# A change to a kernel

A Trainium2 kernel in raw Bass. Each change is traced through the code before it is run; then its result is given, and at the end why.

## The inputs

From the reference program:

~~~python
kernel_name = 'mk_xattn_seq_d4_seqx_r8_132c3b'
~~~

The reference program's inputs, by name, type and shape:

~~~text
x: float32 [16, 56, 256]
ctx_1024: float32 [16, 1500, 128]
pos_1xS: int32 [1, 56]
mask_BxS_ik0: int32 [16, 56]
mask_BxS2_bk0: bool [16, 1500]
L0_xattn_ln_in_w: float32 [256]
L0_xattn_ln_post_attn_w: float32 [256]
L0_xattn_ln_post_cross_w: float32 [256]
L0_xattn_v_qkv: float32 [256, 768]
L0_xattn_l_qkv: float32 [256, 768]
L0_xattn_v_dense: float32 [256, 256]
L0_xattn_l_dense: float32 [256, 256]
L0_xattn_cq_w: float32 [256, 128]
L0_xattn_ckv_w: float32 [128, 256]
L0_xattn_cdense_w: float32 [128, 256]
L0_xattn_v_gate: float32 [256, 688]
L0_xattn_v_up: float32 [256, 688]
L0_xattn_v_down: float32 [688, 256]
L0_xattn_l_gate: float32 [256, 688]
L0_xattn_l_up: float32 [256, 688]
L0_xattn_l_down: float32 [688, 256]
L1_xattn_W_mem: float32 [256, 128]
L1_xattn_W_gate: float32 [256, 512]
L1_xattn_b_gate: float32 [256]
L1_xattn_norm_w: float32 [256]
L2_xattn_ln_q_g: float32 [256]
L2_xattn_ln_q_b: float32 [256]
L2_xattn_Wq: float32 [256, 1024]
L2_xattn_Wkv: float32 [128, 2048]
L2_xattn_Wo: float32 [1024, 256]
L2_xattn_attn_gate: float32 [1]
L2_xattn_ln_ff_g: float32 [256]
L2_xattn_ln_ff_b: float32 [256]
L2_xattn_W1: float32 [256, 1024]
L2_xattn_W2: float32 [1024, 256]
L2_xattn_ff_gate: float32 [1]
L3_xattn_ln_q_g: float32 [256]
L3_xattn_ln_q_b: float32 [256]
L3_xattn_Wq: float32 [256, 1024]
L3_xattn_Wkv: float32 [128, 2048]
L3_xattn_Wo: float32 [1024, 256]
L3_xattn_attn_gate: float32 [1]
L3_xattn_ln_ff_g: float32 [256]
L3_xattn_ln_ff_b: float32 [256]
L3_xattn_W1: float32 [256, 1024]
L3_xattn_W2: float32 [1024, 256]
L3_xattn_ff_gate: float32 [1]
~~~

## The kernel

This version passes the check below. Parts that the changes do not touch are left out, as marked.

~~~python
from contextlib import ExitStack
import numpy as np
import concourse.bass as bass
from concourse import mybir
F32 = mybir.dt.float32
BF16 = mybir.dt.bfloat16
F16 = mybir.dt.float16
I32 = mybir.dt.int32
U8 = mybir.dt.uint8
ALU = mybir.AluOpType
ACT = mybir.ActivationFunctionType
AX_X = mybir.AxisListType.X
P = 128
B, S, D = 16, 56, 256
# ... lines 15 to 75 left out
    earlier = (b[:, None] < b[None, :]).astype(np.float32)
# ... lines 77 to 148 left out
def build(nc, a, out):
    ctx = ExitStack()
    with ctx:
# ... lines 152 to 162 left out
        psum = ctx.enter_context(nc.psum_tensor("psum", [P, 8, 512], F32))
        bank = [psum[:, i, :] for i in range(8)]
# ... lines 165 to 221 left out
        z_v = [t.rearrange("p (t c) -> p t c", t=NT) for t in
               (ctxN_all[:, :], WA[:, 0:NT * C])]
# ... lines 224 to 271 left out
        w_gu = WB[:, 0:5504].rearrange("p (x k m) -> p x k m", x=4, k=KD)
        w_down = WB[:, 5504:8576].rearrange("p (x k m) -> p x k m", x=2, k=MT)
        x_w1 = WB[:, 0:2048].rearrange("p (k m) -> p k m", k=KD)
        x_w2 = WB[:, 2048:4096].rearrange("p (k m) -> p k m", k=FF // P)
        maskf = R[:, 10800:10800 + NK]
        masku = R[:, 12400:12400 + NK // 4].bitcast(U8)
        ints = R[:, 12800:12800 + T].bitcast(I32)
        posi = R[:, 13700:13700 + S].bitcast(I32)
        masktu = R[:, 13900:13900 + B * NT // 4].bitcast(U8)
        masktf = R[:, 13960:13960 + B * NT]
        posf, onehot = R[:, 13760:13760 + S], R[:, 13820:13820 + S]
        QS = R[:, 0:7168].bitcast(F16).rearrange("p (g b n) -> p g b n", b=B, g=QG)
        KS = R[:, 7168:7168 + 4 * NK].bitcast(F16).rearrange("p (s g k) -> p s g k", s=2, g=QG)
        rows = R[:, :].rearrange("p (b h s) -> p b h s", b=B, h=HEADS)
        hv = R[:, 0:MT * T].rearrange("p (m t) -> p m t", m=MT)
        hl = R[:, MT * T:2 * MT * T].rearrange("p (m t) -> p m t", m=MT)
        hid = R[:, 0:(FF // P) * T].rearrange("p (m t) -> p m t", m=FF // P)
        def vector(name, k, l=None):
            return vec[:, VECTORS.index(name), k:k + 1]
        def xvec(which, k, l):
            i = VECTORS.index(f"L{l + 2}_xattn_ln_q_g") + which
            return vec[:, i, k:k + 1]
        def wait_alone(eng, name, value):
            eng.wait_ge(sem(name), value)
            eng.sem_inc(sem("waits_alone"), 1)
        def wait_at(eng, name, value):
            if isinstance(value, int):
                eng.wait_ge(sem(name), value)
            else:
                wait_alone(eng, name, value)
        def emptied(eng, tag):
            n, bk, engine, count, old = ev.at[tag]
            eng.wait_ge(sem("emptied_" + engine), count)
        def take(eng, tag):
            n, bk, engine, count, old = ev.at[tag]
            eng.wait_ge(sem("acc_ready"), n + 1)
            return bank[bk]
        FOURS = 2 * NT // 4
        LANDED = 16 * 2
        CFG = {"x1": dict(pairs=1, rows=P, walks=HB, masked=False)}
        for c in CFG.values():
            c["rounds"] = (c["pairs"] + 3) // 4
            c["per"] = min(4, c["pairs"])
        def entry(eng, col, hi, lo=0):
            return eng.value_load(table[0:1, bass.ds(col, 1)], min_val=lo, max_val=hi)
        def word_of(eng, x, b, l, total):
            if not CFG[x]["masked"]:
                return None, b * CHUNKS, None, None
            word = entry(eng, T_WORD + b, 2 ** (W_FIRST + 2) - 1, 1)
            s, spar = (((word >> w) & (2 * CHUNKS * B - 1)) for w in (W_S, W_SPAR))
            return (word & (2 * CHUNKS - 1)).with_bounds(min_val=1, max_val=CHUNKS), l * total + s, spar, (word >> W_FIRST) & (CHUNKS - 1)
        def walk(eng, x, b, p, l, total, first, main, tail, between):
            if not CFG[x]["masked"]:
                main(b, p, b * CHUNKS, None, None)
                between()
                tail(b, p, b * CHUNKS, None)
                return (b + 1) * CHUNKS
            word = word_of(eng, x, b, l, total)
            n, base = word[0], word[1]
            main(b, p, base, 0, word)
            with eng.If(n > 1):
                with eng.Fori(1, n) as i:
                    tail(b, p, base + i - 1, i - 1)
                    first(b, p, base + i, i, word)
                    main(b, p, base + i, i, word)
            between()
            tail(b, p, base + n - 1, n - 1)
            return base + n
        def over_walks(eng, N, begin, attend):
            begin(0, 0)
            attend(0, 0, False, True)
            with eng.Fori(0, N // 2 - 1) as i:
                attend(2 * i + 1, 1, True, True)
                attend(2 * i + 2, 0, True, True)
            attend(N - 1, 1, True, False)
        def ahead(b, t):
            if b == 0 and t < 2:
                at = (2 * t + 2, 2 * t + 3)
            else:
                at = (4 + t,)
# ... lines 352 to 358 stand in the diff
        SUMS = NT - 3
        ADDED = NT - SUMS
        KR = 3 * GR + QG
        HALF = HEADS * S // 2
        PARTS = 2 * KT
        EXTRA = 49
        def over_batches(eng, step):
            with eng.Fori(0, B // SLOTS - 1) as i:
                for s in range(SLOTS):
                    step(SLOTS * i + s, s, True, True, True, True)
            for s in range(SLOTS):
                step(B - SLOTS + s, s, s < 3, s < 2, s < 1, True)
        def chunk_word(eng, b):
            word = entry(eng, T_WORD + b, 2 ** (W_FIRST + 2) - 1, 1)
            n = (word & (2 * CHUNKS - 1)).with_bounds(min_val=1, max_val=CHUNKS)
            before = (word >> W_MORE) & (2 ** (W_FIRST - W_MORE) - 1)
            return n, before, (word >> W_FIRST) & (CHUNKS - 1)
        def walks(eng, more, step):
            with eng.If(more < 1):
                for b in range(B):
                    step(b, b % SLOTS, b < B - 1, b < B - 2, b < B - 3, False)
            with eng.If(more > 0):
                over_batches(eng, step)
        def over_extras(eng, l, b, more, body):
            n, before, _ = chunk_word(eng, b)
            with eng.If(n > 1):
                with eng.Fori(1, n) as i:
                    x = l * more + before + i - 1
                    body(x, i)
        def extra_step(eng, x, k):
            wait_alone(eng, "x2_extra", x * EXTRA + k + 1)
        SETUP_AT = 2
        block = ctx.enter_context(nc.Block())
        @block.sync
        def _(sp):
            def load(dst, src, name):
                sp.dma_start(dst, src).then_inc(sem(name), 16)
            load(ints[:, :], a["token_types"], "masks_in")
            load(posi[0:S, :], a["positions"], "masks_in")
            load(masku[0:B, :].bitcast(I32), a["mask"], "masks_in")
            load(masktu[0:TK, :].bitcast(I32), a["maskT"], "masks_in")
            load(const[:, :], a["const"], "const_in")
            load(vec[:, :, :], a["vectors"], "const_in")
            load(gates[:, :], a["gates"], "const_in")
            load(X[:, :, :], a["xT"].rearrange("(k p) t -> p k t", p=P), "x_in")
            load(w_qkv[:, 0], a["v_qkv"].rearrange("(k p) m -> p k m", p=P), "qkv_in")
            load(w_qkv[:, 1], a["l_qkv"].rearrange("(k p) m -> p k m", p=P), "qkv_in")
            load(w_dense[:, 0], a["v_dense"].rearrange("(k p) m -> p k m", p=P), "att_in")
            load(w_dense[:, 1], a["l_dense"].rearrange("(k p) m -> p k m", p=P), "att_in")
            load(w_cq, a["cq"].rearrange("(k p) m -> p k m", p=P), "att_in")
            load(w_ck, a["ck"], "att_in")
            load(w_cv, a["cv"], "att_in")
            load(w_cd, a["cdense"], "att_in")
            for x, n in enumerate(("v_gate", "l_gate", "v_up", "l_up")):
                load(w_gu[:, x], a[n].rearrange("(k p) m -> p k m", p=P), "mlp_in")
            full = (MT - 1) * P
            for x, n in enumerate(("v_down", "l_down")):
                load(w_down[:, x, 0:MT - 1], a[n][0:full, :].rearrange("(k p) m -> p k m", p=P), "mlp_in")
                load(w_down[0:MR, x, MT - 1], a[n][full:MLP, :], "mlp_in")
            def chunk(b, c, slot, name):
                load(ctxT[slot][:, :], a["ctxT"][:, bass.ds(b * NK + c * CK, CK)], name)
                load(ctxN[slot][0:TK, :, :].rearrange("p t c -> p (t c)"),
                     a["ctx"][bass.ds((b * CHUNKS + c) * TK, TK), :], name)
            def z_context(b):
                load(z_ctx[b % 2], a["ctxT"][:, b * NK:(b + 1) * NK], f"z_ctx{b % 2}")
            def stack_keys(b):
                sp.wait_ge(sem("z_kl"), PIECES * (b + 1))
                for g in range(QG):
                    for j, src in enumerate((z_kh[b % 2], z_kh[b % 2], z_kl[b % 2])):
                        load(KS[j * GR:(j + 1) * GR, b % 2, g, :], src[g * GR:(g + 1) * GR, :], f"z_stack{b % 2}")
            z_context(0)
            z_context(1)
            sp.wait_ge(sem("sa_out"), HB + 1)
            sp.wait_ge(sem("table_parts"), 1)
            load(bias_rows[:, :], biasb[0:B, :], "bias_kept")
            load(KS[3 * GR:KR].rearrange("p s g k -> p (s g k)"), a["shift"], "z_shift_rows")
            stack_keys(0)
            sp.wait_ge(sem("z_high"), 1)
            sp.wait_ge(sem("z_low"), 1)
            for g in range(QG):
# ... lines 439 to 443 left out
                    sp.wait_ge(sem("z_v"), PIECES * (b + 1))
# ... lines 445 to 664 left out
        def _(act):
# ... lines 666 to 765 left out
                act.wait_ge(sem("z_v"), PIECES * b + c + 1)
# ... lines 767 to 770 left out
                    .then_inc(sem("z_values"), 1)
            def exps(b, t):
# ... lines 773 to 777 left out
                elif b > 0 and t < SUMS - 7:
                    act.wait_ge(sem("z_pv"), g - 3)
                    act.wait_ge(sem("z_sums"), SUMS * (b - 1) + 8 + t)
                elif b > 0:
# ... lines 782 to 805 left out
            for b in range(B):
                for t in range(NT):
# ... lines 808 to 817 left out
                    elif b + 1 < B:
# ... lines 819 to 962 left out
        def _(dve):
# ... lines 964 to 1335 left out
            for l in range(2):
# ... lines 1337 to 1367 left out
                def batch(b, s, nxt, nxt2, nxt3, several):
                    p = s % 2
                    for j in range(PAIRS):
                        if nxt and several:
                            maximum(b + 1, 1 - p, j)
                        elif nxt:
# ... lines 1374 to 1431 left out
        def _(pe):
# ... lines 1433 to 1553 left out
            def keys(b, c, side, bk=7):
# ... lines 1555 to 1557 left out
                        pe.wait_ge(sem("z_values"), PIECES * b)
                elif side == 0 and b > 0:
# ... lines 1560 to 1566 left out
            def values(b, c, side, bk=7):
# ... lines 1568 to 1571 left out
                elif side == 0 and b > 0:
                    pe.wait_ge(sem("z_values"), PIECES * b + c)
# ... lines 1574 to 1576 left out
                                   start=True, stop=True)
                if side == 1:
                    mm.then_inc(sem("z_v"), 1)
            def unit(b, k, lo=4):
                c, i = k // QG, k % QG
                if i == 0:
                    pe.wait_ge(sem("z_kh"), PIECES * b + c + 1)
                if b > 0:
                    pe.wait_ge(sem("z_unit_used"), UNITS * b + k)
                elif k > 2:
                    pe.wait_ge(sem("z_unit_used"), k - 2)
                for j in range(2):
                    g = 2 * (i // 2) + j
                    at = slice(g * GR, (g + 1) * GR)
                    mm = pe.matmul(bank[lo + j][0:PR, 0:PC],
                                   z_dh[at, b, 2 * (i % 2):2 * (i % 2) + 2, :].rearrange("p h s -> p (h s)"),
                                   z_kh[b % 2][at, c * PC:(c + 1) * PC], start=True, stop=True)
                mm.then_inc(sem("z_unit"), 1)
            def turn_maxima(b):
                pe.wait_ge(sem("z_max"), b + 1)
                if b + 1 < B:
                    pe.wait_ge(sem("z_kl"), PIECES * (b + 1) + (1 if b > 0 else PIECES))
                else:
                    pe.wait_ge(sem("z_values"), PIECES * (b + 1))
                for e in range(2):
                    mm = pe.matmul(bank[7][3 * GR:KR, e * PR:(e + 1) * PR], z_max[0:PR, e:PAIRS:2], ident[0:PR, 0:PR],
                                   start=True, stop=True)
                mm.then_inc(sem("z_turned"), 1)
            def scores(b, t):
                if t == 0:
                    pe.wait_ge(sem("z_shifts"), b + 1)
                    pe.wait_ge(sem(f"z_stack{b % 2}"), STACKED * (b // 2 + 1))
                pe.wait_ge(sem("z_probs"), NT * b + t + 1)
                for g in range(QG):
                    mm = pe.matmul(bank[2 * (t % 2) + g // 2][0:TK, g % 2 * GC:(g % 2 + 1) * GC],
                                   KS[0:KR, b % 2, g, t * TK:(t + 1) * TK], QS[0:KR, g, b, :], start=True, stop=True)
                mm.then_inc(sem("z_scores"), 1)
            def sums(b, i):
                if i == ADDED - 1:
                    pe.wait_ge(sem("z_sums"), SUMS * (b + 1))
                part = z_p[(SUMS + 1 + i) % 4] if i < ADDED - 1 else z_sum[b % 2]
                for g in range(QG):
                    mm = pe.matmul(bank[6][g * GR:(g + 1) * GR, GC:2 * GC], z_ones[0:TK, :],
                                   part[0:TK, g * GC:(g + 1) * GC], start=(i == 0), stop=(i == ADDED - 1))
                mm.then_inc(sem("z_added"), 1)
            def attended(b, t):
                if t == 0 and b > 0:
                    pe.wait_ge(sem("z_evacuated"), b)
                if t % 4 == 0:
                    pe.wait_ge(sem("z_values"), PIECES * b + t // 4 + 1)
                pe.wait_ge(sem("z_probs"), NT * b + t + 1 + 2)
                for g in range(QG):
                    q, cols = slice(g * GR, (g + 1) * GR), slice(g * GC, (g + 1) * GC)
                    mm = pe.matmul(bank[6][q, 0:GC], z_v[b % 2][0:TK, t, q], z_p[t % 4][0:TK, cols],
                                   start=(t == 0), stop=(t == NT - 1))
                mm.then_inc(sem("z_pv"), 1)
            def warm(bk, n):
                for _ in range(n):
                    pe.matmul(bank[bk][:, 0:GC], mean, X[:, 0, 0:GC], start=True, stop=True)
            pe.wait_ge(sem("z_clear"), 1)
            for m in range(KD):
                emptied(pe, ("dense0", 1, m))
            for c in range(PIECES):
                for side in range(2):
                    keys(0, c, side, FIRST_KEYS[c])
            pe.wait_ge(sem("n2_std"), 2)
            for c in range(PIECES):
                for side in range(2):
                    values(0, c, side, FIRST_VALUES[c])
            for h in range(2):
                emptied(pe, ("cq", h))
            warm(0, WARM)
            pe.wait_ge(sem("z_high"), 1)
            for k in range(UNITS):
                if k == 1:
                    pe.wait_ge(sem("z_kl"), 2)
                elif k == 2:
                    pe.wait_ge(sem("z_kl"), 3)
                    pe.wait_ge(sem("z_values"), 2)
                unit(0, k, FIRST_UNITS[k % 3])
                if k in KEYS_BEHIND:
# ... lines 1658 to 1667 stand in the diff
            unit(1, 1)
            for b in range(B):
                for t in range(NT):
                    for m, k in ahead(b, t)[0:1]:
                        unit(m, k)
                    if b + 1 < B and t == TURN_AT:
                        turn_maxima(b + 1)
                    for turn in range(2):
                        if b + 1 < B and t in VALUES_AT and VALUES_AT[t][1] != turn:
                            values(b + 1, *VALUES_AT[t])
                        if b + 2 < B and t in KEYS_AT and KEYS_AT[t][1] != turn:
                            keys(b + 2, *KEYS_AT[t])
                        if turn == 0 and t + 1 < NT:
                            scores(b, t + 1)
                        elif turn == 0 and b + 1 < B:
                            scores(b + 1, 0)
                    attended(b, t)
                    for m, k in ahead(b, t)[1:2]:
                        unit(m, k)
                sums(b, 0)
                if b + 2 < B:
                    keys(b + 2, *KEYS_AT[NT])
                for i in range(1, ADDED):
                    sums(b, i)
            pe.wait_ge(sem("z_done"), B)
            def attention(x, l, total, even, odd):
                c = CFG[x]
                n, M, rounds, per, N = c["pairs"], c["rows"], c["rounds"], c["per"], c["walks"]
                U = n if c["masked"] else CHUNKS * n
                def scores(b, p, e0, i, u, cid, landed):
                    g, j = e0 * n + u, u % n
                    if u == 0:
                        pe.wait_ge(sem(f"xchunk_in{p}" if c["masked"] else f"m_ctx{p}"), landed)
                    pe.wait_ge(sem(x + "_expd"), g + 1)
                    if not c["masked"]:
                        for j in range(2):
                            mm = pe.matmul(bank[u % 2][QP * j:QP * (j + 1), 0:CK], m_q[p][:, j, :],
                                           m_ctxT[p][j][:, u * CK:(u + 1) * CK], start=True, stop=True)
                    else:
                        pe.matmul(bank[u % 2][0:M, 0:CK], pe_q[p][:, j * M:(j + 1) * M], ctxT[p],
                                  start=True, stop=False)
                        mm = pe.matmul(bank[u % 2][0:M, 0:CK],
                                       selb[:, :, :].rearrange("p b m -> p (b m)")[:, bass.ds(b * PR, M)],
                                       biasb[:, bass.ds(cid * CK, CK)], start=False, stop=True)
                    mm.then_inc(sem(x + "_scores"), 1)
                def turn(e0, u):
                    g = e0 * n + u
                    pe.wait_ge(sem(x + "_expd"), g + 1 + 2)
                    pe.wait_ge(sem(x + "_pT"), g + 1)
                    for t in range(KT):
                        mm = pe.transpose(bank[4 + u % 2][0:TK, t * M:(t + 1) * M],
                                          probs[u % 2][0:M, t:CK:KT], ident[0:M, 0:M])
                    mm.then_inc(sem(x + "_turned"), 1)
                def attended(p, e0, u):
                    g = e0 * n + u
                    pe.wait_ge(sem(x + "_pT"), g + 1 + 2)
                    pe.wait_ge(sem(x + "_added"), g + 1 + 2)
                    if not c["masked"] and u == 0:
                        pe.wait_ge(sem("m_rows"), FOURS * e0 // CHUNKS + FOURS + 1)
                    for t in range(KT):
                        if not c["masked"]:
                            for j in range(2):
                                q = slice(QP * j, QP * (j + 1))
                                mm = pe.matmul(bank[6 + u % 2][q, 0:C], pT[u % 2][0:TK, t, q],
                                               m_ctxN[p][j][0:TK, u * KT + t, :], start=(t == 0), stop=(t == KT - 1))
                        else:
                            mm = pe.matmul(bank[6 + u % 2][0:M, 0:C], pT[u % 2][0:TK, t, 0:M],
                                           ctxN[p][0:TK, t, :], start=(t == 0), stop=(t == KT - 1))
                    mm.then_inc(sem(x + "_pv"), 1)
                def of_chunk(b, p, i, word):
                    if not c["masked"]:
                        return None, LANDED * (b - p) // 2 + LANDED
                    cid = word[3] if isinstance(i, int) else entry(pe, T_LIST + i * B + b, CHUNKS - 1)
                    return cid, (l * (odd if p else even) + word[2] + i) * 32 + 32
                def first(b, p, e0, i, word):
                    cid, landed = of_chunk(b, p, i, word)
                    scores(b, p, e0, i, 0, cid, landed)
                    scores(b, p, e0, i, 1, cid, landed)
                def rows_of_context(b, p, f):
                    if f == 0:
# ... lines 1748 to 2023 left out
    both = lambda n, f=lambda v: v: c(np.stack([f(i[f"L{k}_xattn_{n}"]) for k in (2, 3)]))
# ... lines 2025 to 2040 left out
~~~

## The check

Each version is built for the chip and then run in the instruction-level simulator with its race detector on. The run must end, and the outputs must be finite and agree with the reference within bounds. A version can fail by a data race, a semaphore race, a deadlock, NaN or inf, wrong values, a read of memory that it has not written, or a refusal by the build. The simulator fills memory that was never written with NaN and refuses most reads of bytes that still belong to an earlier tile. The race detector takes semaphore waits and drains, with what follows from them, as order. Queue order serves between TensorE's matmuls and transposes, except in the row-tile case below; on another engine it does not order a compute instruction's write after an earlier compute instruction's read, whatever the distance. It also counts as data races, when nothing orders them, two engines on one PSUM bank and 32-partition quadrant, reads included; two matmuls from different row tiles of one tiling mode into one bank and quadrant; and two Pool instructions in which different Q7 cores both read or both write the same 16 partitions, the cores being counted from each operand's start partition. A wait on an engine's compute instruction covers its earlier compute instructions. Most reads of SBUF or PSUM bytes last written under another tensor's name are refused, padding included.

## Change 1, to the kernel above

~~~diff
--- before.py
+++ after.py
@@ -352,7 +352,7 @@
             return [(b + 1 + k // UNITS, k % UNITS) for k in at if b + 1 + k // UNITS < B]
         FIRST_KEYS, FIRST_VALUES, FIRST_UNITS = (4, 5, 2), (3, 6, 7), (0, 4, 2)
         KEYS_BEHIND = {3: 0, 6: 1, 9: 2}
-        WARM = 6
+        WARM = 12
         VALUES_AT = {0: (0, 0), 1: (0, 1), 2: (1, 0), 3: (1, 1), 4: (2, 0), 5: (2, 1)}
         KEYS_AT = {6: (0, 0), 7: (0, 1), 9: (1, 0), 10: (1, 1), 11: (2, 0), 12: (2, 1)}
         TURN_AT = 8
@@ -1658,10 +1658,10 @@
                     for side in range(2):
                         keys(1, KEYS_BEHIND[k], side)
                 elif k > 1:
-                    warm(6, 1)
+                    warm(6, 2)
             turn_maxima(0)
             unit(1, 0)
-            warm(6, 2)
+            warm(6, 4)
             pe.wait_ge(sem("z_queries"), STACKED)
             pe.wait_ge(sem("z_shift_rows"), 16)
             scores(0, 0)
~~~

### Trace

1. The diff, hunk by hunk.
- Hunk 1: `WARM` goes from 6 to 12. The only printed use is `warm(0, WARM)`, so bank 0 receives twelve matmuls instead of six.
- Hunk 2, first line: `warm(6, 1)` becomes `warm(6, 2)` in the `k` loop over `unit(0, k, ...)`; bank 6.
- Hunk 2, second line: `warm(6, 2)` becomes `warm(6, 4)` after `unit(1, 0)`; bank 6.
- No semaphore, shape, index or name is touched.

2. The repeated instruction. The body of `warm` is `pe.matmul(bank[bk][:, 0:GC], mean, X[:, 0, 0:GC], start=True, stop=True)` under `for _ in range(n)`. It writes PSUM columns 0 to GC on 128 partitions and reads `mean` and `X[:, 0, 0:GC]` from SBUF. The loop variable is discarded, so every trip has the same operands. TensorE reading SBUF and writing fp32 PSUM is legal, and no new bytes are allocated. There is no `then_inc` and no wait, so the counts of `z_unit`, `z_turned` and `z_scores` stay as they were.

3. Neighbours of hunk 1. Before it stand `emptied(pe, ("cq", h))` for h = 0, 1, each a `wait_ge` on an `emptied_` semaphore. After it come `pe.wait_ge(sem("z_high"), 1)` and `unit(0, 0, FIRST_UNITS[0])`, with lo = 0, which writes banks 0 and 1. Trips 7 to 12 lie between trip 6 and that wait. Could another engine touch bank 0 during trips 7 to 12? The waits that precede trip 1 also precede trip 12. The first increment after them is `mm.then_inc(sem("z_unit"), 1)` in `unit(0, 0)`, and a wait on it covers all earlier TensorE instructions. Trip 12 therefore has the same predecessors and successors as trip 6.

4. Do the extra trips spoil unit 0's result in bank 0? The Trainium skill, page "PSUM — Partial Sum Buffer", states that matmuls start and complete in program order, so PSUM writes land in issue order. All twelve writes land before the `unit` matmul, which has `start=True` and overwrites `[0:PR, 0:PC]`.

5. Row tiles. `unit` reads 	`z_dh[at, ...]` with `at = slice(g * GR, (g + 1) * GR)`, a partial row range, and queue order does not serve between matmuls from different row tiles of one tiling mode into one bank and quadrant. Does the warm matmul clash with it? The rule concerns different row tiles of one tiling mode. The warm's moving operand `X[:, 0, 0:GC]` spans all 128 partitions, one full tile. The added trips conflict among themselves only within that same tile, where queue order holds.

6. The `k` loop by hand. `KEYS_BEHIND = {3: 0, 6: 1, 9: 2}`.
- k = 0: unit into banks 0, 1; no warm.
- k = 1: unit into banks 4, 5; `k > 1` is false, no warm.
- k = 2: waits `z_kl >= 3` and `z_values >= 2`, unit into banks 2, 3, then two warms into bank 6.
- k = 3: `keys(1, 0, side)` into default bank 7; no warm.
- k = 4: unit into banks 4, 5, two warms into bank 6.
- The last k: `UNITS` is defined in lines left out; the branch is the same as for k = 4 unless k is 3, 6 or 9.

7. Is bank 6 still being read at k = 2? `FIRST_VALUES = (3, 6, 7)` puts piece c = 1 of `values(0, ...)` in bank 6. ScalarE waits `z_v >= PIECES * b + c + 1` and then increments `z_values`, so for b = 0 piece 0 gives 1 and piece 1 gives 2. The body of that evacuation is left out. The line `pe.wait_ge(sem("z_values"), 2)` at k = 2 stands before the first warm into bank 6, and both trips follow it. `FIRST_KEYS = (4, 5, 2)` and the unit banks 0 to 5 never name bank 6.

8. After `unit(1, 0)`. That unit uses lo = 4, banks 4 and 5; `turn_maxima(0)` uses bank 7. Four warms go into bank 6, followed by waits on `z_queries` and `z_shift_rows` and `scores(0, 0)` into banks 0 and 1. The next printed writer of bank 6 is `attended(0, 0)`, with `start=(t == 0)` true, and `sums(0, 0)` with `start=(i == 0)`. No accumulation group is open in bank 6 during the warms, so their clearing of written-bits harms nothing. The warm data in `[:, 0:GC]` is overwritten per `q` range, and its value is identical after two trips or four.

9. The SBUF reads. Could a later write of `X` or `mean` overtake trips 3 and 4? Those writers are in lines left out. Any order from the TensorE side goes through an increment; the next one is `z_scores` in `scores(0, 0)`, which follows all four trips. No increment falls between old and new trips, so no wait can cover one without the other.

10. Weighing. Only counts of an identical, semaphore-free matmul rise, by well under a microsecond per place. No fault was found, and no wait value moved, so a deadlock has no source. The riskiest new access is the second warm write into bank 6 at k = 2 against ScalarE's read of piece 1, closed by `pe.wait_ge(sem("z_values"), 2)`. The version should pass.

Verdict before the run: it passes the check (chance of passing: 96 in 100).

### Result

The version passed the check. It also gave the right result on a Trainium2 chip.

## Why change 1 passed

A near version failed with a data race:

~~~text
PsumBankConflict: PSUM bank conflict (core 0): PE WRITE(psum) and the earlier Activation READ(psum) both use PSUM bank 6, partitions 0-31, and nothing orders them: the earlier instruction is Activation instruction #74 and engine PE is only synchronized with Activation instructions through #72.
Prior Instruction I-5668 : ACT Activation wait:S[z_v]>=2 out=[dt.float32@ctxN_set+512:[[1536, 125], [1, 512]]] in=[dt.float32@psum_set+3072:[[4096, 125], [1, 512]], 0, 1, 0] func=ActivationFunctionType.Copy  update:S[z_values]++1
[cut]
~~~

From that version to this one:

~~~diff
--- before.py
+++ after.py
@@ -1658,5 +1658,5 @@
                     for side in range(2):
                         keys(1, KEYS_BEHIND[k], side)
-                else:
+                elif k > 1:
                     warm(6, 2)
             turn_maxima(0)
~~~

The change raises the trip counts of `warm` and nothing else. Each trip is the same matmul, with no wait and no `then_inc`, so an added trip follows the same waits and precedes the same increments as the trip beside it.

The exposed place is bank 6 in the `k` loop. `FIRST_VALUES` is `(3, 6, 7)`, so piece 1 of `values(0, ...)` lands in bank 6, and ScalarE copies it out after `z_v >= 2` and increments `z_values`. TensorE is ordered after that copy by `pe.wait_ge(sem("z_values"), 2)` at `k == 2`. The guard `elif k > 1:` keeps the warm writes of this loop behind that wait.

The near version has `else:` there, so `warm(6, 2)` also runs at k = 0 and k = 1, before the wait. The message reports a PE write on bank 6, partitions 0-31, against I-5668, the Copy with `wait:S[z_v]>=2` at offset 3072, which is 6 × 512. It does not print the PE instruction; the warms at k = 0 and k = 1 are the only instructions that the near version adds, and the message does not say which of them it is.

The rule comes from the message and from the Trainium skill, page "PSUM — Partial Sum Buffer": two engines on one bank and quadrant at once raise a collision error, so a semaphore must separate them. The near version on a chip: not run.

The trace in hindsight. Step 7 decided it, together with step 6, which showed no warm at k = 0 and k = 1 and placed both trips at k = 2 behind `pe.wait_ge(sem("z_values"), 2)`. No step on order or data is found false. The timing remark of step 10, well under a microsecond per place, is not supported: the shape of `QS` and the bank use in `scores` give `GC` = 224, and the Trainium skill, page "TensorE: Matmul & The Clock Gate", puts the gap between cold bf16 matmuls at N / 1.2 ns, so the six added trips into bank 0 take at least about 1.1 microseconds on a cold array. The verdict did not rest on that remark.

Step 7 rested on the left-out evacuation body; I-5668 confirms a read of bank 6 after `z_v >= 2` that increments `z_values`. Step 6 left `UNITS` open. Steps 3 and 9 rested on left-out readers of bank 0 and writers of `X` and `mean`, and step 5 took the unprinted shape of `mean` as a full tile. The race detector found no conflict at those places, and the chip gave the right result.

To carry over. When filler matmuls into a PSUM bank are multiplied or their guard is changed, run the loop by hand and check that the first trip that writes the bank stands after the semaphore wait on the other engine's last read of that bank.
